# A change to a kernel

A Trainium2 kernel in raw Bass. Each change is traced through the code before it is run; then its result is given, and at the end why.

## The inputs

From the reference program:

~~~python
kernel_name = 'mk_early_fusion_d1_tok_img768_r4_755968'
~~~

The reference program's inputs, by name, type and shape:

~~~text
x: float32 [32, 64, 64, 3]
txt: float32 [32, 32, 192]
L0_tok_W: float32 [768, 192]
L0_tok_b: float32 [192]
L0_tok_pos_emb: float32 [16, 192]
L0_attn_Wq: float32 [192, 192]
L0_attn_bq: float32 [192]
L0_attn_Wk: float32 [192, 192]
L0_attn_bk: float32 [192]
L0_attn_Wv: float32 [192, 192]
L0_attn_bv: float32 [192]
L0_attn_Wo: float32 [192, 192]
L0_attn_bo: float32 [192]
L0_ffn_gate_w: float32 [8, 192]
L0_ffn_w13: float32 [8, 1024, 192]
L0_ffn_w2: float32 [8, 192, 512]
L0_ffn_norm_w: float32 [8, 192]
~~~

## The kernel

This version passes the check below. Parts that the changes do not touch are left out, as marked.

~~~python
from contextlib import ExitStack
import numpy as np
import concourse.bass as bass
from concourse import mybir
F32 = mybir.dt.float32
F32R = mybir.dt.float32r
BF16 = mybir.dt.bfloat16
U32 = mybir.dt.uint32
ALU = mybir.AluOpType
ACT = mybir.ActivationFunctionType
AX = mybir.AxisListType
P = 128
B, IMG, PATCH, CH = 32, 64, 16, 3
NPATCH = (IMG // PATCH) ** 2
PDIM = PATCH * PATCH * CH
PK = PDIM // P
NTXT = 32
S = NPATCH + NTXT
D = 192
D0, D1 = P, D - P
VW = 2 * D + 8
HEADS, HD = 12, 16
HG = HEADS // 4
NS = B // 2
GROUPS = 4
TPG = 3
HALF = 64
N = B * S
NT = N // P
GT = TPG * P
# ... lines 31 to 39 left out
assert CAP == 480 and N == 1536 and GT == 8 * S and NT == GROUPS * TPG
def shape_constants():
    c = {}
    half = D // 2
    inv = (1.0 / np.float32(10000.0) ** (np.arange(half, dtype=np.float32) * np.float32(2.0) / np.float32(D))).astype(np.float32)
    ang = (np.arange(S, dtype=np.float32)[:, None] * inv[None, :]).astype(np.float32)
    cos, sin = np.cos(ang), np.sin(ang)
    rope = np.zeros((P, TPG, 2, half), np.float32)
    pairs = np.concatenate([head_at(c) * (HD // 2) + np.arange(HD // 2) for c in range(HEADS)])
    for t in range(TPG):
        place = (t * P + np.arange(P)) % S
        rope[:, t, 0] = cos[place][:, pairs]
        rope[:, t, 1] = sin[place][:, pairs]
    c["rope"] = rope.reshape(P, -1)
    mask = np.zeros((P, S), np.float32)
    causal = np.where(np.tril(np.ones((S, S), bool)), 0.0, -1.0e30).astype(np.float32)
    for lo in (0, HALF):
        mask[lo:lo + S] = causal
    c["mask"] = mask
    experts = np.tile(np.arange(E, dtype=np.float32), (P, 1))
    power = np.full((P, TPG), -0.5, np.float32)
    ids = (np.arange(NT)[None, :] * P + np.arange(P)[:, None]).astype(np.float32)
    spare = (N + np.arange(E * CAP) // E).reshape(P, SPP).astype(np.float32)
# ... lines 63 to 68 stand in the diff
SPARE0 = IDS0 + NT
SMALL = SPARE0 + SPP
def head_at(place):
    g, r, j = place // 4, place // 2 % 2, place % 2
    return r * (HEADS // 2) + 2 * g + j
# ... lines 74 to 83 stand in the diff
def tile_of_slot(i):
    return (2 * S * i + 2 * S - 1) // P
def last_slot_of_tile(T):
    return (P * T + P - 1) // (2 * S)
BATCHES = [(0, 1, 2), (3, 4, 5), (6, 7), (8,), (9,), (10,), (11,)]
NB = len(BATCHES)
def slot_of_route(n):
    return slot_of_projection(BATCHES[n][-1])
def slot_of_dispatch(T):
# ... lines 93 to 99 stand in the diff
            return ctx.enter_context(nc.sbuf_tensor(name, shape, dt))
        def sem(name):
# ... lines 102 to 107 stand in the diff
        maskb_sb = sb("maskb_sb", [P, HEADS // 2, S], BF16)
        small_sb = sb("small_sb", [P, SMALL])
        orderf_sb = sb("orderf_sb", [P, P])
# ... lines 111 to 113 left out
        patch_sb = sb("patch_sb", [P, PK, B * NPATCH])
        posb_sb = sb("posb_sb", [P, D])
        tokb_sb = sb("tokb_sb", [P, D])
        ptok_sb = sb("ptok_sb", [P, GROUPS, D])
# ... lines 118 to 124 left out
        h_all = sb("h_all", [P, NT, D])
# ... lines 126 to 131 left out
        xT0 = sb("xT0", [P, GT])
        xT1 = sb("xT1", [D1 + 1, GT])
# ... lines 134 to 136 left out
        qT = sb("qT", [P, HG, GT + NPATCH])
        kbd = sb("kbd", [P, HG, 2, GT])
        vbd = sb("vbd", [P, 2, 2, HEADS // 2, 2, HD + 1])
        sm = sb("sm", [P, HEADS * S])
# ... lines 141 to 145 left out
        oT0 = sb("oT0", [P, GT])
        oT1 = sb("oT1", [D1 + 1, GT])
# ... lines 148 to 190 left out
        scores_ps = ctx.enter_context(nc.psum_tensor("banks01", [P, 2, 512], F32))
        bank = [scores_ps[:, 0, :], scores_ps[:, 1, :]]
        bank += [ctx.enter_context(nc.psum_tensor(f"bank{i}", [P, 512], F32)) for i in range(2, 8)]
        v_ps = bank[5][:, 0:D]
        xt0_ps, xt1_ps = bank[5][:, D:D + P], bank[5][0:D1, D + P:D + 2 * P]
        ow = HEADS * (HD + 1)
        pv_ps = bank[6][:, 0:ow]
        ot0_ps, ot1_ps = bank[6][:, ow:ow + P], bank[6][0:D1, ow + P:ow + 2 * P]
        proj_ps, gate_ps = bank[7][:, 0:D], bank[7][:, D:D + E]
        p0 = 2 * D
# ... lines 201 to 214 stand in the diff
        s_pe_tok = sem("patch_product"); s_posum = sem("pos_bias_sum"); s_ptok = sem("patch_tokens_ready")
        s_idle = sem("idle_operand_ready"); s_pre = sem("vector_pre_step"); s_ones = sem("constants_set")
        s_order = sem("order_bf16"); s_maskb = sem("mask_bf16")
        s_stats = sem("statistics1"); s_var1 = sem("variance1_ready"); s_rstd1 = sem("rstd1_ready"); s_std1 = sem("std1_ready")
        s_xn = sem("xn_ready"); s_xt = sem("xn_turned"); s_xT = sem("xT_ready")
        s_qkp = sem("qk_product"); s_vp = sem("v_product"); s_rsum = sem("rope_parts"); s_rope = sem("qk_product_read"); s_qk = sem("qk_ready")
        s_v = sem("v_ready"); s_qkt = sem("qk_turned"); s_qkT = sem("qkT_ready")
        s_sc = sem("scores"); s_sh = sem("scores_shifted"); s_exp = sem("exp_ready")
        s_pt = sem("probs_turned"); s_pT = sem("pT_ready"); s_mx = sem("maximum_ready")
        s_pv = sem("values_product"); s_rden = sem("denominator_ready"); s_att = sem("attention_ready")
        s_ot = sem("attention_turned"); s_oT = sem("oT_ready"); s_proj = sem("projection")
        s_res = sem("residual_added"); s_st2 = sem("statistics2"); s_mv2 = sem("mean_variance2")
        s_var2 = sem("variance2_ready"); s_rstd2 = sem("rstd2_ready"); s_x2 = sem("x2_ready")
        s_avg = sem("mean_weights_set"); s_mean = sem("gate_column_means"); s_gc = sem("gate_centred")
        s_wog = sem("wo_times_gate"); s_wogc = sem("wo_times_gate_copied")
        s_lg = sem("logits_ready"); s_top = sem("logits_sorted"); s_choice = sem("choice_ready")
        s_chosen = sem("chosen_ready"); s_diff = sem("logit_gap"); s_ratio = sem("ratio_ready")
        s_hot = sem("hot_ready"); s_hots = sem("hots_ready"); s_pos = sem("positions"); s_slot = sem("slot_ready")
        s_posr = sem("positions_read"); s_pk = sem("position_picked"); s_gapu = sem("logit_gap_unscaled")
        s_wsum = sem("second_weight_spread"); s_wone = sem("weights_unscaled"); s_w = sem("weights_in_rows")
        s_total = sem("weight_total"); s_first = sem("first_weight"); s_disp = sem("slots_written")
        s_raw = sem("w13_in"); s_w2 = [sem("w2_in_even"), sem("w2_in_odd")]; s_nw = sem("norm_w_in")
        s_zs = [sem("slots_in_even"), sem("slots_in_odd")]
        s_zn = sem("z_scaled"); s_zt = sem("z_turned"); s_zh = sem("z_high"); s_z = sem("z_ready")
        s_wh = sem("weights_high"); s_wl = sem("weights_rest")
        s_up = sem("up_product"); s_silu = sem("silu_ready"); s_hT = sem("hidden_ready")
        s_down = sem("down_product"); s_yx = sem("y_plus_x"); s_yw = sem("y_weighted")
        s_tok = sem("token_index"); s_add = sem("added")
        block = ctx.enter_context(nc.Block())
        h_by_group = h_all[:, :, :].rearrange("p (g t) d -> p g t d", t=TPG)
        def load_text(eng, groups, done):
            pieces = []
            for b in range(8):
                lo = b * S + NPATCH
                while lo < (b + 1) * S:
                    hi = min((b + 1) * S, lo // P * P + P)
                    pieces.append((lo // P, lo % P, b, lo - b * S - NPATCH, hi - lo))
                    lo = hi
# ... lines 253 to 274 stand in the diff
            sp.dma_start(wot1_sb[:, :], wot[P:D, :]).then_inc(s_wo, 16)
            sp.dma_start(orderf_sb[:, :], order).then_inc(s_order_in, 16)
            def place(groups, done):
                for b in range(8):
                    t, at = divmod(b * S, P)
                    sp.dma_start(h_by_group[at:at + NPATCH, groups, t, :],
                                 ptok_sb[b * NPATCH:(b + 1) * NPATCH, groups, :]).then_inc(done, 16)
            sp.wait_ge(s_ptok, 2)
            place(slice(1, 2), s_place1)
            sp.wait_ge(s_ptok, 4)
            place(slice(2, 4), s_place23)
            sp.wait_ge(s_zero, 1)
            sp.dma_start(out[N:N + CAP, :].rearrange("(c p) d -> p c d", p=CR),
                         zero_sb[0:CR, 0:CC, 0:D]).then_inc(s_h_out, 16)
            sp.dma_start(nw0_sb[:, :], normw[0:P, :]).then_inc(s_nw, 16)
            for lo in (0, D1):
                sp.dma_start(nw1_sb[lo:lo + D1, :], normw[P:D, :]).then_inc(s_nw, 16)
            def load_w13(e):
                sp.dma_start(rawa_sb[:, :], w13[bass.ds(e * D, P), :]).then_inc(s_raw, 16)
                for lo in (0, D1):
                    sp.dma_start(rawb_sb[lo:lo + D1, :], w13[bass.ds(e * D + P, D1), :]).then_inc(s_raw, 16)
            def load_w2(e, par):
                sp.dma_start(w2_sb[:, par, :, :],
                             w2[bass.ds(e * H, H), :].rearrange("(m p) d -> p m d", p=P)).then_inc(s_w2[par], 16)
            def load_slots(e, par):
                sp.dma_start(zs[:, par, :, :].unsqueeze(2),
# ... lines 301 to 305 left out
            def residual(tiles):
                sp.wait_ge(s_res, tiles.stop)
                sp.dma_start(ho[:, tiles, :], h_all[:, tiles, :]).then_inc(s_h_out, 16)
            for g in range(GROUPS - 1):
                residual(slice(TPG * g, TPG * (g + 1)))
            sp.wait_ge(s_disp, 16 + 32 * NT)
            load_slots(0, 0)
            load_slots(1, 1)
            residual(slice(NT - TPG, NT))
            sp.wait_ge(s_wl, 2)
            load_w13(1)
            with sp.Fori(1, E // 2) as pair:
                for par in range(2):
                    e = pair * 2
                    sp.wait_ge(s_wl, 2 * (e + par))
                    load_w13(e + par)
                    sp.wait_ge(s_down, 2 * (e + (par - 1)))
                    load_w2(e + par, par)
                    sp.wait_ge(s_yw, CC * (e + (par - 1)))
                    sp.wait_ge(s_tok, e + (par - 1))
                    load_slots(e + par, par)
        @block.tensor
        def _(pe):
            def stay_warm(n, b=0):
                for _ in range(n):
                    pe.matmul(bank[b][:, :], idle_sb[:, 0:P], idle_sb[:, :], start=True, stop=True)
            done = {"v": 0, "turned": 0, "positions": 0}
            def gate_means():
                pe.wait_ge(s_avg, 1)
                pe.wait_ge(s_wqkv, 32)
                pe.matmul(mean_ps, sm[:, 0:P], wqkv0_sb[:, 2 * D:VW], start=True, stop=False)
                pe.matmul(mean_ps, sm[0:D1, 0:P], wqkv1_sb[0:D1, 2 * D:VW], start=False, stop=True).then_inc(s_mean, 1)
# ... lines 338 to 343 left out
            def patch_product(g):
                if g == 1:
                    pe.wait_ge(s_patch_rest, 16)
                if g == 3:
                    pe.wait_ge(s_ptok, 2)
                for k in range(PK):
                    mm = pe.matmul(token_ps[g], patch_sb[:, k, g * P:(g + 1) * P], tokw_sb[:, k, :],
                                   start=(k == 0), stop=(k == PK - 1))
                mm.then_inc(s_pe_tok, 1)
            def turn_xn(T):
                pe.wait_ge(s_xn, T + 1)
                if T >= 1:
                    pe.wait_ge(s_xT, T)
                if done["v"]:
                    pe.wait_ge(s_v, 2 * done["v"])
                done["turned"] += 1
                pe.transpose(xt0_ps, xn[:, T % 2, 0:D0], ident_sb[:, :])
                pe.transpose(xt1_ps, xn[:, T % 2, D0:D], ident_sb[:, :]).then_inc(s_xt, 1)
            def qk_product(T):
                cols = slice(T % TPG * P, (T % TPG + 1) * P)
                pe.wait_ge(s_xT, T + 1)
                if T >= 1:
                    pe.wait_ge(s_rope, T)
                pe.matmul(bank[4][:, 0:VW], xT0[:, cols], wqkv0_sb[:, 0:VW], start=True, stop=False)
                pe.matmul(bank[4][:, 0:VW], xT1[:, cols], wqkv1_sb[:, 0:VW], start=False, stop=True).then_inc(s_qkp, 1)
            def turn_qk(T):
                for r in (1, 0):
                    pe.wait_ge(s_qk, 2 * T + 2 - r)
                    if T >= 1:
                        pe.wait_ge(s_qkT, 5 * T if r == 0 else 5 * T - 1)
                    for g in range(HG):
                        mm = pe.transpose(bank[2 + r][:, g * P:(g + 1) * P],
                                          qk[:, r, 4 * g:4 * g + 4, :].rearrange("p a b -> p (a b)"), ident_sb[:, :])
                    mm.then_inc(s_qkt, 1)
            def v_product(i):
                assert done["turned"] > tile_of_slot(i)
                pe.wait_ge(s_xT, done["turned"])
# ... lines 381 to 391 left out
            def scores(i):
# ... lines 393 to 400 left out
                for g in range(HG):
                    for two in range(2):
                        lo, at = two * HALF, (2 * (i % 4) + two) * S
                        for r in range(2):
                            half = slice(r * HALF, (r + 1) * HALF)
                            o = bank[r][lo:lo + HALF, g * 2 * S:(g + 1) * 2 * S]
                            mm = pe.matmul(o.rearrange("p (j k) -> p j k", k=S), qT[half, g, at:at + HALF],
                                           kbd[half, g, :, at:at + S], start=False, stop=(g == HG - 1))
                mm.then_inc(s_sc, 1)
            def turn_probs(i):
                pe.wait_ge(s_exp, i + 1)
                for p in range(HEADS // 2):
                    mm = pe.transpose(bank[p // 3][:, (p % 3) * P:(p % 3 + 1) * P],
                                      pr[:, 2 * p:2 * p + 2, :].rearrange("p a b -> p (a b)"), ident_sb[:, :])
                    if p % 3 == 2:
                        mm.then_inc(s_pt, 1)
            def values(i):
                pe.wait_ge(s_pT, 2 * (i + 1))
                pe.wait_ge(s_v, 2 * (i + 1))
                if i == 0:
                    pe.wait_ge(s_ptok, 4)
                if i >= 1:
                    pe.wait_ge(s_oT, i)
                for p in range(HEADS // 2):
                    for two in range(2):
                        lo = two * HALF
                        w = 2 * (HD + 1)
                        mm = pe.matmul(pv_ps[lo:lo + HALF, p * w:(p + 1) * w],
                                       pT[:, i % 2, p, lo:lo + HALF],
                                       vbd[:, i % 2, two, p, :, :].rearrange("p a b -> p (a b)"),
# ... lines 431 to 436 left out
            def project(T):
                cols = slice(T % TPG * P, (T % TPG + 1) * P)
# ... lines 439 to 441 left out
                if done["positions"]:
                    pe.wait_ge(s_posr, min(2, done["positions"]))
                pe.matmul(bank[7][:, 0:D + E], oT0[:, cols], wo0_sb[:, :], start=True, stop=False)
                pe.matmul(bank[7][:, 0:D + E], oT1[:, cols], wo1_sb[:, :], start=False, stop=True).then_inc(s_proj, 1)
            def positions(n):
# ... lines 447 to 459 left out
                done["positions"] += 1
                mm.then_inc(s_pos, 1)
            pe.wait_ge(s_idle, 1)
            stay_warm(11)
# ... lines 464 to 487 stand in the diff
                if i < NS:
                    if i == 0:
                        pe.wait_ge(s_maskb, 1)
                        pe.wait_ge(s_ptok, 1)
# ... lines 492 to 497 left out
                if i + 1 < NS:
                    v_product(i + 1)
                if i >= 1:
                    if i == NS:
                        stay_warm(1, 2)
# ... lines 503 to 522 stand in the diff
                for T in range(NT):
                    if slot_of_projection(T) == i:
# ... lines 525 to 530 stand in the diff
            stay_warm(3, 2)
            positions(NB - 1)
            def turn(e, par):
                for n, (zn, wide) in enumerate(((zn0, "c d -> c d"), (zn1, "c a d -> c (a d)"))):
                    pe.wait_ge(s_zn, 2 * e + (n + 1))
                    for c in range(CC):
                        mm = pe.transpose(bank[4 + n][:, c * CR:(c + 1) * CR], zn[:, c].rearrange(wide),
                                          ident_sb[0:CR, 0:CR])
                    mm.then_inc(s_zt, 1)
            def expert(e, e0, par, more):
                pe.wait_ge(s_wl, 2 * (e + 1))
                pe.wait_ge(s_zh, 2 * e + 1)
                for m in range(MH):
# ... lines 544 to 546 left out
                    for r in range(2):
                        cols = slice(r * H + m * P, r * H + (m + 1) * P)
                        o = bank[q + r][:, 0:CAP]
# ... lines 550 to 562 left out
                if not more:
                    pe.wait_ge(s_yx, 2 * e)
                    for c, parts in ((0, (0, 1, 2)), (1, (0,)), (0, (3,)), (1, (1, 2, 3)),
# ... lines 566 to 570 left out
                        for m in parts:
                            mm = pe.matmul(bank[LAST_BANKS[c]][0:CR, 0:D], hT[:, m, c * CR:(c + 1) * CR],
# ... lines 573 to 576 left out
                for c, parts in ((0, (0, 1, 2)), (2, (0, 1, 2)), (0, (3,)), (2, (3,)),
# ... lines 578 to 584 left out
                    for m in parts:
                        mm = pe.matmul(bank[6 + c // 2][0:CR, (c % 2) * D:(c % 2 + 1) * D],
# ... lines 587 to 591 left out
            stay_warm(8)
            pe.wait_ge(s_disp, 16 + 32 * NT)
            stay_warm(10)
# ... lines 595 to 598 left out
                expert(pair * 2, 2, 0, True)
                expert(pair * 2 + 1, 3, 1, True)
            expert(E - 2, E - 2, 0, True)
# ... lines 602 to 615 stand in the diff
                act.wait_ge(s_xt, T + 1)
                if g >= 1:
                    act.wait_ge(s_qkp, T - TPG + 1)
                    act.wait_ge(s_vp, 4 * (g - 1) + 2 + t)
                act.copy(xT0[:, cols], xt0_ps)
                act.copy(xT1[0:D1, cols], xt1_ps).then_inc(s_xT, 1)
            def copy_k(T, js):
                t, g = T % TPG, T // TPG
                act.wait_ge(s_qkt, 2 * T + 1)
                if g >= 1:
                    act.wait_ge(s_sc, 4 * (g - 1) + 2 + t)
                for j in js:
                    act.copy(kbd[32 * j:32 * j + 32, :, j % 2, t * P:(t + 1) * P],
                             bank[3][32 * j:32 * j + 32, 0:HG * P].rearrange("p (g k) -> p g k", g=HG)).then_inc(s_qkT, 1)
            def copy_q(T):
                t = T % TPG
                act.wait_ge(s_qkt, 2 * T + 2)
                act.copy(qT[:, :, t * P:(t + 1) * P],
                         bank[2][:, 0:HG * P].rearrange("p (g k) -> p g k", g=HG)).then_inc(s_qkT, 1)
            def copy_v(i):
# ... lines 636 to 638 left out
                for odd in range(2):
                    lo = odd * HALF
                    act.copy(vbd[lo:lo + S, i % 2, :, :, odd, 0:HD],
                             v_ps[lo:lo + S, :].rearrange("p (b a d) -> p b a d", b=2, d=HD)).then_inc(s_v, 1)
            def exponential(i):
# ... lines 644 to 646 left out
                act.activation(pr[:, :, 0:S], sm[:, :].rearrange("p (h k) -> p h k", k=S), ACT.Exp,
                               scale=HD ** -0.5).then_inc(s_exp, 1)
            def copy_pT(i):
                for r in range(2):
# ... lines 651 to 653 left out
                    act.copy(pT[:, i % 2, 3 * r:3 * r + 3, :].rearrange("p a b -> p (a b)"),
                             bank[r][:, 0:3 * P]).then_inc(s_pT, 1)
            def copy_oT(i):
# ... lines 657 to 660 left out
                for o, ps, n in ((oT0, ot0_ps, P), (oT1, ot1_ps, D1)):
                    ins = act.copy(o[0:n, j * 2 * S:(j + 1) * 2 * S].rearrange("p (b s) -> p b s", b=2),
                                   ps.rearrange("p (b s) -> p b s", b=2)[:, :, 0:S])
                ins.then_inc(s_oT, 1)
            def ratios(n):
                tl = slice(BATCHES[n][0], BATCHES[n][-1] + 1)
                act.wait_ge(s_diff, n + 1)
# ... lines 668 to 678 stand in the diff
                if i < NS:
                    exponential(i)
                if i + 1 < NS:
# ... lines 682 to 688 left out
                    act.copy(wo1_sb[:, D:D + E], wog1_ps).then_inc(s_wogc, 1)
                if i < NS:
                    copy_pT(i)
# ... lines 692 to 698 stand in the diff
            ratios(NB - 2)
            ratios(NB - 1)
            def prepare(e, e0, par):
# ... lines 702 to 704 left out
                act.mul(z0h[:, par, :], bank[4][:, 0:CAP], nw0_sb[:, bass.ds(e, 1)]).then_inc(s_zh, 1)
                act.wait_ge(s_zt, 2 * e + 2)
                act.mul(z1[:, par, :], bank[5][:, 0:CAP], nw1_sb[:, bass.ds(e, 1)]).then_inc(s_zh, 1)
# ... lines 708 to 711 left out
            def expert(e, e0, par, more):
                for m in range(MH):
# ... lines 714 to 716 left out
                    act.activation(sg[:, m % 2, :], bank[2 * (m % 2)][:, 0:CAP], ACT.Silu).then_inc(s_silu, 1)
# ... lines 718 to 739 left out
        def _(dve):
            dve.memset(idle_sb[:, :], 0.0).then_inc(s_idle, 1)
            dve.memset(vbd[:, :, :, :, :, :], 0.0).then_inc(s_pre, 1)
# ... lines 743 to 745 left out
            dve.memset(qT[:, :, GT:GT + NPATCH], 0.0)
            dve.memset(pr[:, :, :], 0.0)
            dve.memset(every_sb[:, :], 1.0)
# ... lines 749 to 755 stand in the diff
            def patch_tokens(g):
                dve.wait_ge(s_pe_tok, g + 1)
# ... lines 758 to 765 stand in the diff
                if T == 2 * TPG:
                    dve.wait_ge(s_place23, 128)
                dve.bn_stats(stats[:, T, :], h_all[:, T, :]).then_inc(s_stats, 1)
                dve.wait_ge(s_stats, 2 * T + 1)
                dve.bn_aggr(mv[:, T, :], stats[:, T, :]).then_inc(s_stats, 1)
                dve.wait_ge(s_stats, 2 * T + 2)
                dve.tensor_scalar(ve1[:, T:T + 1], mv[:, T, 1:2], LN_EPS, None, ALU.add).then_inc(s_var1, 1)
            def norm1(T):
                dve.wait_ge(s_rstd1, T + 1)
                if T >= 2:
                    dve.wait_ge(s_xt, T - 1)
                dve.tensor_scalar(xn[:, T % 2, :], h_all[:, T, :], mv[:, T, 0:1], rstd1[:, T:T + 1],
                                  ALU.subtract, ALU.mult).then_inc(s_xn, 1)
                dve.reciprocal(std1[:, T:T + 1], rstd1[:, T:T + 1]).then_inc(s_std1, 1)
            def rope_parts(T):
                t = T % TPG
                dve.wait_ge(s_qkp, T + 1)
                if T >= 1:
                    dve.wait_ge(s_qk, 2 * T)
                q4 = bank[4][:, 0:2 * D].rearrange("p (r n two) -> p r n two", r=2, two=2)
                rc4 = rc[:, :].rearrange("p (r n two) -> p r n two", r=2, two=2)
                rs4 = rs[:, :].rearrange("p (r n two) -> p r n two", r=2, two=2)
                cos = rope_sb[:, t, 0, :].unsqueeze(1)
                sin = rope_sb[:, t, 1, :].unsqueeze(1).to_broadcast([P, 2, D // 2])
                dve.tensor_tensor(rc4, q4, cos.unsqueeze(3).to_broadcast([P, 2, D // 2, 2]), ALU.mult)
                dve.scalar_tensor_tensor(rs4[:, :, :, 0], q4[:, :, :, 1], -1.0, sin, ALU.mult, ALU.mult)
                dve.tensor_tensor(rs4[:, :, :, 1], q4[:, :, :, 0], sin, ALU.mult).then_inc(s_rsum, 1)
                dve.wait_ge(s_std1, T + 1)
                dve.tensor_scalar(gx[:, T, :], bank[4][:, 2 * D:VW], std1[:, T:T + 1], None,
                                  ALU.mult).then_inc(s_rope, 1)
            def shift(i):
# ... lines 797 to 799 left out
                sc = scores_ps[:, :, 0:HEADS // 2 * S].rearrange("p r (h k) -> p r h k", k=S)
# ... lines 801 to 803 left out
                dve.tensor_tensor(sm[:, :].rearrange("p (r h k) -> p r h k", r=2, k=S), sc,
                                  mx2.unsqueeze(3).to_broadcast([P, 2, HEADS // 2, S]), ALU.subtract).then_inc(s_sh, 1)
            def attention(i):
                dve.wait_ge(s_pv, i + 1)
                o4 = pv_ps.rearrange("p (h d) -> p h d", h=HEADS)
                dve.reciprocal(rden[:, :], o4[:, :, HD]).then_inc(s_rden, 1)
# ... lines 810 to 812 left out
                dve.tensor_tensor(att[:, :].rearrange("p (h d) -> p h d", h=HEADS), o4[:, :, 0:HD],
                                  rden[:, :].unsqueeze(2).to_broadcast([P, HEADS, HD]),
                                  ALU.mult).then_inc(s_att, 1)
            def residual(T):
                dve.wait_ge(s_proj, T + 1)
                dve.tensor_tensor(lg[:, T, :], gate_ps, gx[:, T, :], ALU.add).then_inc(s_lg, 1)
                dve.tensor_tensor(h_all[:, T, :], proj_ps, h_all[:, T, :], ALU.add).then_inc(s_res, 1)
# ... lines 820 to 822 left out
                dve.bn_stats(st2[:, T, :], h_all[:, T, :]).then_inc(s_st2, 1)
# ... lines 824 to 829 left out
                dve.tensor_scalar(ve2[:, T, 1:2], mv2[:, T, 1:2], 1.0 + RMS_EPS / 4, LN_EPS * RMS_EPS / 4,
                                  ALU.mult, ALU.add).then_inc(s_var2, 1)
            def norm2(T):
# ... lines 833 to 835 left out
                dve.tensor_scalar(rows[:, T, 0:D], h_all[:, T, :], mv2[:, T, 0:1], rstd2[:, T, 0:1],
                                  ALU.subtract, ALU.mult).then_inc(s_x2, 1)
            def route1(n):
# ... lines 839 to 848 left out
                dve.tensor_tensor(hots[:, lo:hi, :], hot[:, lo:hi, 0, :], hot[:, lo:hi, 1, :],
                                  ALU.add).then_inc(s_hots, 1)
# ... lines 851 to 855 left out
            def weights(n):
                lo, hi, nt = BATCHES[n][0], BATCHES[n][-1] + 1, len(BATCHES[n])
                dve.wait_ge(s_ratio, n + 1)
                dve.tensor_scalar(total[:, lo:hi], ratio[:, lo:hi], 1.0, None, ALU.add).then_inc(s_total, 1)
                if nt == 1:
                    dve.scalar_tensor_tensor(wone[:, lo, :], hot[:, lo, 1, :], ratio[:, lo:hi], hot[:, lo, 0, :],
                                             ALU.mult, ALU.add).then_inc(s_wone, 1)
# ... lines 863 to 874 left out
                dve.tensor_tensor(wone[:, lo:hi, :], wsum[:, lo:hi, :], hot[:, lo:hi, 0, :], ALU.add).then_inc(s_wone, 1)
# ... lines 876 to 879 left out
            def route2(n):
# ... lines 881 to 886 left out
                dve.tensor_reduce(pk[:, lo:hi, :].rearrange("p a b -> p (a b)"),
                                  posk[:, lo:hi, :, :].rearrange("p a b e -> p (a b) e"),
                                  AX.X, ALU.add).then_inc(s_pk, 1)
                dve.wait_ge(s_pk, n + 1)
# ... lines 891 to 926 stand in the diff
                        route2(n)
                for T in range(NT):
                    if slot_of_projection(T) + 1 == i:
                        norm2(T)
# ... lines 931 to 937 stand in the diff
                    norm1(TPG)
                for n in range(NB - 1):
                    if slot_of_route(n) + 1 == i:
# ... lines 941 to 947 left out
                for T in range(TPG + 1, NT):
                    if slot_of_first_transposes(T) == i + 1:
                        statistics1(T)
# ... lines 951 to 971 left out
            def z_rest(e, par):
                dve.wait_ge(s_zh, 2 * e + 1)
                dve.scalar_tensor_tensor(z0l[:, par, :], bank[4][:, 0:CAP], nw0_sb[:, bass.ds(e, 1)],
# ... lines 975 to 977 left out
                dve.scalar_tensor_tensor(low, bank[5][D1:P, 0:CAP], nw1_sb[D1:P, bass.ds(e, 1)],
                                         low.bitcast(F32), ALU.mult, ALU.subtract).then_inc(s_z, 1)
            def expert(e, e0, par, more):
                for m in range(MH):
# ... lines 982 to 984 left out
                    dve.tensor_tensor(hT[:, m, :], sg[:, m % 2, :], bank[2 * (m % 2) + 1][:, 0:CAP],
# ... lines 986 to 992 left out
                else:
                    for c in range(CC):
# ... lines 995 to 997 left out
                        dve.tensor_tensor(yx[:, c, :], bank[LAST_BANKS[c]][0:CR, 0:D], zs[:, par, c, 0:D],
                                          ALU.add).then_inc(s_yx, 1)
                    return
                for r in range(2):
# ... lines 1002 to 1004 left out
                    dve.tensor_tensor(yx[:, 2 * r:2 * r + 2, :],
                                      bank[6 + r][0:CR, 0:2 * D].rearrange("p (a d) -> p a d", a=2),
                                      zs[:, par, 2 * r:2 * r + 2, 0:D], ALU.add).then_inc(s_yx, 1)
# ... lines 1008 to 1015 left out
                expert(pair * 2 + 1, 3, 1, True)
            expert(E - 2, E - 2, 0, True)
            expert(E - 1, E - 1, 1, False)
# ... lines 1019 to 1024 stand in the diff
                pool.wait_ge(s_var1, T + 1)
                pool.tensor_tensor(rstd1[:, T:T + 1], ve1[:, T:T + 1], small_sb[:, POW0:POW0 + 1],
                                   ALU.pow).then_inc(s_rstd1, 1)
# ... lines 1028 to 1030 left out
            def rope_sums(T):
                pool.wait_ge(s_rsum, T + 1)
                if T >= 1:
                    pool.wait_ge(s_qkt, 2 * T)
                for r in (1, 0):
                    pool.tensor_tensor(qk[:, r, :, 0:HD],
                                       rc[:, r * D:(r + 1) * D].rearrange("p (h d) -> p h d", d=HD),
                                       rs[:, r * D:(r + 1) * D].rearrange("p (h d) -> p h d", d=HD),
                                       ALU.add).then_inc(s_qk, 1)
            def dispatch(T):
# ... lines 1041 to 1044 left out
                for k in range(2):
                    pool.indirect_dma_start(
                        out=slots, out_offset=bass.IndirectOffsetOnAxis(ap=slot[:, T, k:k + 1], axis=0),
                        in_=rows[:, T, :], in_offset=None,
# ... lines 1049 to 1059 stand in the diff
                if i == 1:
                    pool.wait_ge(s_zero, 1)
                    pool.wait_ge(s_place1, 128)
                    pool.wait_ge(s_place23, 128)
                    pool.dma_start(slots.rearrange("(p r) c -> p r c", p=P), zero_sb[:, :, :]).then_inc(s_disp, 16)
                for T in range(NT - 1):
                    if slot_of_dispatch(T) == i:
# ... lines 1067 to 1073 stand in the diff
                    if slot_of_projection(T) == i:
                        rstd_second(T)
                for T in range(TPG + 1, NT):
                    if slot_of_first_transposes(T) == i + 1:
                        rstd_first(T)
            dispatch(NT - 1)
            pool.wait_ge(s_h_out, 16 * (1 + GROUPS))
            for e in range(E):
# ... lines 1082 to 1084 left out
                for c in range(CC):
                    pool.wait_ge(s_yw, CC * e + c + 1)
                    pool.indirect_dma_start(
                        out=out, out_offset=bass.IndirectOffsetOnAxis(ap=tok[:, e, c:c + 1], axis=0),
                        in_=yw[:, c, :], in_offset=None,
# ... lines 1090 to 1096 stand in the diff
    import concourse.bacc as bacc
    from concourse.bass_utils import run_bass_kernel_spmd
    g = IMG // PATCH
    a = {k: np.asarray(v) for k, v in locals().copy().items() if isinstance(v, np.ndarray) or hasattr(v, "dtype")}
# ... lines 1101 to 1107 stand in the diff
        "tokb": np.tile(a["L0_tok_b"][None, :], (P, 1)),
        "tokw": a["L0_tok_W"].reshape(PK, P, D).transpose(1, 0, 2),
        "wqkv": np.concatenate([
            np.concatenate([a["L0_attn_Wq"][:, by_place], a["L0_attn_Wk"][:, by_place], a["L0_ffn_gate_w"].T,
                            a["L0_attn_Wv"][:, by_parity]], axis=1),
            np.concatenate([a["L0_attn_bq"][by_place], a["L0_attn_bk"][by_place], np.zeros(E, np.float32),
                            a["L0_attn_bv"][by_parity]])[None, :]], axis=0),
        "wo": np.concatenate([a["L0_attn_Wo"], a["L0_attn_bo"][None, :]], axis=0),
        "wot": np.concatenate([a["L0_attn_Wo"], a["L0_attn_bo"][None, :]], axis=0).T,
        "w13": a["L0_ffn_w13"].transpose(0, 2, 1).reshape(E * D, 2 * H),
        "w2": a["L0_ffn_w2"].transpose(0, 2, 1).reshape(E * H, D),
# ... lines 1119 to 1123 left out
    for name in _INS:
        arr = np.ascontiguousarray(arrays[name])
# ... lines 1126 to 1130 left out
    return got[:N].reshape(B, S, D)
~~~

## The check

Each version is built for the chip and then run in the instruction-level simulator with its race detector on. The run must end, and the outputs must be finite and agree with the reference within bounds. A version can fail by a data race, a semaphore race, a deadlock, NaN or inf, wrong values, a read of memory that it has not written, or a refusal by the build. The simulator fills memory that was never written with NaN and refuses most reads of bytes that still belong to an earlier tile.

## Change 1, to the kernel above

~~~diff
--- before.py
+++ after.py
@@ -63,6 +63,11 @@
     c["small"] = np.concatenate([experts, power, ids, spare], axis=1)
     c["order"] = (np.arange(P)[:, None] < np.arange(P)[None, :]).astype(np.float32)
     c["ident"] = np.eye(P, dtype=np.float32)
+    sel = np.zeros((P, TPG, P), np.float32)
+    for n in range(GT):
+        if n % S < NPATCH:
+            sel[n // S * NPATCH + n % S, n // P, n % P] = 1.0
+    c["sel"] = sel.reshape(P, -1)
     return c
 EXP0, POW0 = 0, E
 IDS0 = POW0 + TPG
@@ -74,10 +79,10 @@
 def slot_of_first_transposes(T):
     return 4 * (T // TPG - 1) + T % TPG
 def slot_of_qk_product(T):
-    return max(0, 4 * (T // TPG - 1) + 1 + T % TPG)
+    return 4 * (T // TPG - 1) + 1 + T % TPG
 def slot_of_qk_transposes(T):
     if T < TPG:
-        return T - 1
+        return T - 2
     return 4 * (T // TPG - 1) + 2 + T % TPG
 def slot_of_projection(T):
     return 4 * (T // TPG) + 2 + T % TPG
@@ -93,7 +98,7 @@
     n = [T in b for b in BATCHES].index(True)
     return min(NS, slot_of_route(n) + 2 + BATCHES[n].index(T) + (T == 8))
 def build(nc, patches, txt, posb, tokb, tokw, wqkv, wo, wot, w13, w2, normw,
-          rope, mask, small, order, ident, out):
+          rope, mask, small, order, ident, sel, text0, out):
     slots = nc.dram_tensor("slots", (E * CAP, ROW), F32, kind="Internal").ap()
     with ExitStack() as ctx:
         def sb(name, shape, dt=F32):
@@ -102,6 +107,7 @@
             return ctx.enter_context(nc.semaphore(name))
         idle_sb = sb("idle_sb", [P, 512], BF16)
         ident_sb = sb("ident_sb", [P, P])
+        sel_sb = sb("sel_sb", [P, TPG, P])
         identb_sb = sb("identb_sb", [P, P], BF16)
         rope_sb = sb("rope_sb", [P, TPG, 2, D // 2])
         mask_sb = sb("mask_sb", [P, S])
@@ -201,14 +207,15 @@
         pos_ps = [bank[7][:, p0:p0 + TPG * E]] * 2 + [bank[4][:, 0:TPG * E]] * (NB - 2)
         mean_ps = bank[7][:, p0:p0 + E]
         wog0_ps, wog1_ps = bank[7][:, p0:p0 + E], bank[7][0:D1 + 1, p0 + E:p0 + 2 * E]
+        first_ps = [bank[4][:, 0:D], bank[1][:, 0:D], bank[3][:, 0:D]]
         token_ps = [bank[0][:, 0:D], bank[6][:, 0:D], bank[7][:, 0:D], bank[6][:, 0:D]]
         s_patch = sem("patch_in"); s_tokw = sem("tokw_in"); s_posb = sem("posb_in")
         s_ident = sem("ident_in"); s_rope_in = sem("rope_in"); s_mask = sem("mask_in"); s_order_in = sem("order_in")
         s_wqkv = sem("wqkv_in"); s_wo = sem("wo_in"); s_small = sem("small_in")
-        s_txt = [sem(f"txt_in_tile{t}") for t in range(TPG)]
+        s_text0 = sem("text_in_group0"); s_sel_in = sem("selection_in")
+        s_sel = sem("patch_tokens_selected"); s_h0 = sem("tokens_of_group0"); s_kbd0 = sem("kbd_cleared")
         s_txt_rest = sem("txt_in_other_groups")
         s_patch_rest = sem("other_patches_in")
-        s_place = [sem(f"patch_tokens_placed_tile{t}") for t in range(TPG)]
         s_place1 = sem("patch_tokens_placed_group1"); s_place23 = sem("patch_tokens_placed_groups2and3")
         s_h_out = sem("h_out")
         s_zero = sem("zero_ready"); s_zeroed = sem("rows_zeroed")
@@ -253,22 +260,23 @@
             assert [sum(p[0] == t for p in pieces) for t in range(TPG)] == [3, 3, 3]
             for t, at, b, s0, n in pieces:
                 eng.dma_start(h_by_group[at:at + n, groups, t, :],
-                              txt.rearrange("(g b) s d -> b s g d", b=8)[b, s0:s0 + n, groups, :]).then_inc(done[t], 16)
+                              txt.rearrange("(g b) s d -> b s g d", b=8)[b, s0:s0 + n, groups, :]).then_inc(done, 16)
         @block.sync
         def _(sp):
             sp.dma_start(tokw_sb[:, :, :], tokw).then_inc(s_tokw, 16)
             sp.dma_start(patch_sb[:, :, 0:P], patches[:, :, 0:P]).then_inc(s_patch, 16)
+            sp.dma_start(sel_sb[:, :, :], sel.rearrange("p (t m) -> p t m", t=TPG)).then_inc(s_sel_in, 16)
             sp.dma_start(posb_sb[:, :], posb).then_inc(s_posb, 16)
             sp.dma_start(tokb_sb[:, :], tokb).then_inc(s_posb, 16)
+            sp.dma_start(h_all[:, 0:TPG, :], text0).then_inc(s_text0, 16)
             sp.dma_start(small_sb[:, :], small).then_inc(s_small, 16)
             sp.dma_start(ident_sb[:, :], ident).then_inc(s_ident, 16)
             sp.dma_start(wqkv0_sb[:, :], wqkv[0:P, :]).then_inc(s_wqkv, 16)
             sp.dma_start(wqkv1_sb[:, :], wqkv[P:D + 1, :]).then_inc(s_wqkv, 16)
             sp.dma_start(rope_sb[:, :, :, :], rope.rearrange("p (t r n) -> p t r n", t=TPG, r=2)).then_inc(s_rope_in, 16)
             sp.dma_start(mask_sb[:, :], mask).then_inc(s_mask, 16)
-            sp.wait_ge(s_place[0], 48)
             sp.dma_start(patch_sb[:, :, P:4 * P], patches[:, :, P:4 * P]).then_inc(s_patch_rest, 16)
-            load_text(sp, slice(1, GROUPS), [s_txt_rest] * TPG)
+            load_text(sp, slice(1, GROUPS), s_txt_rest)
             sp.dma_start(wo0_sb[:, 0:D], wo[0:P, :]).then_inc(s_wo, 16)
             sp.dma_start(wo1_sb[:, 0:D], wo[P:D + 1, :]).then_inc(s_wo, 16)
             sp.dma_start(wot0_sb[:, :], wot[0:P, :]).then_inc(s_wo, 16)
@@ -464,24 +472,28 @@
             pe.wait_ge(s_tokw, 16)
             pe.wait_ge(s_patch, 16)
             patch_product(0)
+            stay_warm(2)
+            pe.wait_ge(s_ptok, 1)
+            pe.wait_ge(s_sel_in, 16)
+            for t in range(TPG):
+                pe.matmul(first_ps[t], sel_sb[:, t, :], ptok_sb[:, 0, :], start=True, stop=True).then_inc(s_sel, 1)
+            gate_means()
+            stay_warm(5)
             pe.wait_ge(s_ident, 16)
-            pe.wait_ge(s_ptok, 1)
-            stay_warm(4)
-            gate_means()
-            stay_warm(4)
-            pe.wait_ge(s_place[0], 48)
-            stay_warm(5)
             turn_xn(0)
+            stay_warm(2)
+            turn_xn(1)
             pe.wait_ge(s_ones, 1)
             pe.wait_ge(s_gc, 2)
             qk_product(0)
             v_product(0)
-            turn_xn(1)
-            patch_product(1)
-            turn_qk(0)
             qk_product(1)
             turn_xn(2)
-            patch_product(2)
+            pe.wait_ge(s_h0, 3)
+            turn_qk(0)
+            patch_product(1)
+            qk_product(2)
+            turn_qk(1)
             for i in range(NS + 1):
                 if i >= 1:
                     values(i - 1)
@@ -503,20 +515,15 @@
                     turn_attention(i - 1)
                     if i == NS:
                         stay_warm(1, 2)
-                for T in range(1, NT):
+                for T in range(2, NT):
                     if slot_of_qk_transposes(T) == i:
                         turn_qk(T)
-                for T in range(2, NT):
+                for T in range(TPG, NT):
                     if slot_of_qk_product(T) == i:
                         qk_product(T)
                 if i == 0:
+                    patch_product(2)
                     patch_product(3)
-                if i == NS - 1:
-                    stay_warm(4, 2)
-                if i < NS:
-                    turn_probs(i)
-                if i == NS - 1:
-                    stay_warm(3, 2)
                 if i == 1:
                     pe.wait_ge(s_ptok, 3)
                     wo_times_gate()
@@ -525,6 +532,12 @@
                         if T == 0:
                             pe.wait_ge(s_wogc, 2)
                         project(T)
+                if i == NS - 1:
+                    stay_warm(4, 2)
+                if i < NS:
+                    turn_probs(i)
+                if i == NS - 1:
+                    stay_warm(3, 2)
                 for T in range(TPG, NT):
                     if slot_of_first_transposes(T) == i:
                         turn_xn(T)
@@ -602,14 +615,8 @@
             expert(E - 1, E - 1, 1, False)
         @block.scalar
         def _(act):
-            load_text(act, slice(0, 1), s_txt)
             act.wait_ge(s_idle, 1)
             act.activation(mx[:, 0:1], idle_sb[:, 0:1], ACT.Exp)
-            act.wait_ge(s_ptok, 1)
-            for b in range(8):
-                t, at = divmod(b * S, P)
-                act.dma_start(h_all[at:at + NPATCH, t, :],
-                              ptok_sb[b * NPATCH:(b + 1) * NPATCH, 0, :]).then_inc(s_place[t], 16)
             def copy_xT(T):
                 t, g = T % TPG, T // TPG
                 cols = slice(t * P, (t + 1) * P)
@@ -668,11 +675,14 @@
                 act.activation(ratio[:, tl], gapd[:, tl], ACT.Exp).then_inc(s_ratio, 1)
             act.wait_ge(s_ones, 1)
             copy_xT(0)
+            copy_xT(1)
             copy_v(0)
-            copy_xT(1)
+            copy_xT(2)
+            act.wait_ge(s_kbd0, 1)
             copy_k(0, range(4))
             copy_q(0)
-            copy_xT(2)
+            copy_k(1, range(4))
+            copy_q(1)
             for i in range(NS + 1):
                 if i >= 1:
                     copy_oT(i - 1)
@@ -692,7 +702,7 @@
                 for T in range(TPG, NT):
                     if slot_of_first_transposes(T) == i:
                         copy_xT(T)
-                for T in range(1, NT):
+                for T in range(2, NT):
                     if slot_of_qk_transposes(T) == i:
                         copy_k(T, range(4))
                         copy_q(T)
@@ -749,7 +759,7 @@
             dve.memset(sm[:, 0:P], 1.0 / D).then_inc(s_avg, 1)
             dve.wait_ge(s_pre, 1)
             dve.memset(vbd[0:HALF, :, :, :, 0, HD:HD + 1], 1.0)
-            dve.memset(vbd[HALF:P, :, :, :, 1, HD:HD + 1], 1.0)
+            dve.memset(vbd[HALF:P, :, :, :, 1, HD:HD + 1], 1.0).then_inc(s_ones, 1)
             dve.wait_ge(s_posb, 32)
             dve.tensor_tensor(posb_sb[:, :], posb_sb[:, :], tokb_sb[:, :], ALU.add).then_inc(s_posum, 1)
             dve.wait_ge(s_posum, 1)
@@ -758,8 +768,11 @@
                 dve.tensor_tensor(ptok_sb[:, g, :], token_ps[g], posb_sb[:, :], ALU.add).then_inc(s_ptok, 1)
             def statistics1(T):
                 if T < TPG:
-                    dve.wait_ge(s_txt[T], 48)
-                    dve.wait_ge(s_place[T], 48 if T < 2 else 32)
+                    dve.wait_ge(s_sel, T + 1)
+                    if T == 0:
+                        dve.wait_ge(s_text0, 16)
+                    dve.tensor_tensor(h_all[:, T, :], first_ps[T], h_all[:, T, :], ALU.add).then_inc(s_h0, 1)
+                    dve.wait_ge(s_h0, T + 1)
                 if T == TPG:
                     dve.wait_ge(s_txt_rest, 16 * 9)
                     dve.wait_ge(s_place1, 128)
@@ -891,36 +904,36 @@
                 dve.scalar_tensor_tensor(slot[:, lo:hi, :], pk[:, lo:hi, :], float(E), chosen[:, lo:hi, :],
                                          ALU.mult, ALU.add).then_inc(s_slot, 1)
             patch_tokens(0)
-            dve.memset(kbd[:, :, :, :], 0.0).then_inc(s_ones, 1)
             statistics1(0)
+            statistics1(1)
+            norm1(0)
+            statistics1(2)
+            norm1(1)
             dve.wait_ge(s_mean, 1)
             dve.tensor_tensor(wqkv0_sb[:, 2 * D:VW], wqkv0_sb[:, 2 * D:VW], mean_ps, ALU.subtract).then_inc(s_gc, 1)
             dve.tensor_tensor(wqkv1_sb[0:D1, 2 * D:VW], wqkv1_sb[0:D1, 2 * D:VW], mean_ps[0:D1, :],
                               ALU.subtract).then_inc(s_gc, 1)
+            norm1(2)
             dve.wait_ge(s_ident, 16)
             dve.wait_ge(s_mask, 16)
             dve.tensor_copy(identb_sb[:, :], ident_sb[:, :])
             dve.tensor_copy(maskb_sb[:, :, :], mask_sb[:, :].unsqueeze(1).to_broadcast([P, HEADS // 2, S])).then_inc(s_maskb, 1)
-            norm1(0)
-            statistics1(1)
-            norm1(1)
             dve.wait_ge(s_rope_in, 16)
             rope_parts(0)
-            statistics1(2)
+            rope_parts(1)
             patch_tokens(1)
-            norm1(2)
-            rope_parts(1)
-            patch_tokens(2)
+            rope_parts(2)
             for i in range(NS + 1):
                 if i >= 1:
                     attention(i - 1)
                 if i < NS:
                     shift(i)
                 if i == 0:
-                    patch_tokens(3)
+                    patch_tokens(2)
                     dve.wait_ge(s_order_in, 16)
                     dve.tensor_copy(order_sb[:, :], orderf_sb[:, :]).then_inc(s_order, 1)
                     statistics1(TPG)
+                    patch_tokens(3)
                 for n in range(NB - 1):
                     if slot_of_route(n) + 1 == i:
                         logit_gap(n)
@@ -931,7 +944,7 @@
                 for T in range(TPG + 1, NT):
                     if slot_of_first_transposes(T) == i:
                         norm1(T)
-                for T in range(2, NT):
+                for T in range(TPG, NT):
                     if slot_of_qk_product(T) == i:
                         rope_parts(T)
                 if i == 0:
@@ -1019,6 +1032,7 @@
         @block.gpsimd
         def _(pool):
             pool.memset(zero_sb[:, :, :], 0.0).then_inc(s_zeroed, 1)
+            pool.memset(kbd[:, :, :, :], 0.0).then_inc(s_kbd0, 1)
             pool.wait_ge(s_small, 16)
             pool.tensor_copy(rows[:, :, ID_COL], small_sb[:, IDS0:IDS0 + NT])
             def rstd_first(T):
@@ -1049,11 +1063,12 @@
                         bounds_check=E * CAP - 1, oob_is_err=False).then_inc(s_disp, 16)
             rstd_first(0)
             rstd_first(1)
+            rstd_first(2)
             rope_sums(0)
-            rstd_first(2)
             pool.wait_ge(s_zeroed, 1)
             pool.tensor_copy(zero_sb[:, :, ID_COL], small_sb[:, SPARE0:SPARE0 + SPP]).then_inc(s_zero, 1)
             rope_sums(1)
+            rope_sums(2)
             for i in range(NS + 1):
                 if i == 0:
                     rstd_first(TPG)
@@ -1067,7 +1082,7 @@
                         if T == 0:
                             pool.wait_ge(s_disp, 16)
                         dispatch(T)
-                for T in range(2, NT):
+                for T in range(TPG, NT):
                     if slot_of_qk_product(T) == i:
                         rope_sums(T)
                 for T in range(NT):
@@ -1090,7 +1105,7 @@
                         bounds_check=N + CAP - 1, oob_is_err=True, compute_op=ALU.add).then_inc(s_add, 16)
             pool.wait_ge(s_add, 64 * E)
 _INS = ["patches", "txt", "posb", "tokb", "tokw", "wqkv", "wo", "wot", "w13", "w2", "normw",
-        "rope", "mask", "small", "order", "ident"]
+        "rope", "mask", "small", "order", "ident", "sel", "text0"]
 def kernel(x, txt, L0_tok_W, L0_tok_b, L0_tok_pos_emb, L0_attn_Wq, L0_attn_bq, L0_attn_Wk, L0_attn_bk,
            L0_attn_Wv, L0_attn_bv, L0_attn_Wo, L0_attn_bo, L0_ffn_gate_w, L0_ffn_w13, L0_ffn_w2,
            L0_ffn_norm_w):
@@ -1101,7 +1116,10 @@
     flat = a["x"].reshape(B, g, PATCH, g, PATCH, CH).transpose(2, 4, 5, 0, 1, 3).reshape(PK, P, B * NPATCH)
     by_place = np.concatenate([head_at(c) * HD + np.arange(HD) for c in range(HEADS)])
     by_parity = np.arange(D).reshape(HEADS // 2, 2, HD).transpose(1, 0, 2).reshape(-1)
+    text0 = np.zeros((8, S, D), np.float32)
+    text0[:, NPATCH:] = a["txt"][:8]
     arrays = {
+        "text0": text0.reshape(TPG, P, D).transpose(1, 0, 2),
         "patches": flat.transpose(1, 0, 2),
         "txt": a["txt"],
         "posb": np.tile(a["L0_tok_pos_emb"], (P // NPATCH, 1)),
~~~

### Trace

1. Hunks in order.
   - Host constant `sel` [P, 3*P].
   - `slot_of_qk_product` loses its clamp; `slot_of_qk_transposes` gives T-2 for T<3.
   - `build` takes `sel, text0`; new `sel_sb` (1536 bytes a partition).
   - New `first_ps` in banks 4, 1 and 3; new `s_text0, s_sel_in, s_sel, s_h0, s_kbd0`; `s_txt` and `s_place` lists removed.
   - `load_text` takes one semaphore. SP loads `sel_sb` and `h_all[:, 0:3]`, and loses `wait_ge(s_place[0], 48)`.
   - PE prologue: two warm-ups right after `patch_product(0)`, three selection matmuls, reordered turns and products.
   - PE loop: `patch_product(2)` enters slot 0, and `project` precedes `turn_probs`.
   - ACT: group 0 text load and placement DMAs removed; copies reordered.
   - DVE: `s_ones` moves to the vbd memset; `statistics1` adds `first_ps`; order changed.
   - Pool: memset of `kbd` with `s_kbd0`; rope sums reordered.
   - Host: `text0`, `_INS`.

2. Host side. For n=0, `sel[0, 0, 0]=1`. For n=383, 383%48=47, which is at least 16, so no entry. The last patch token is n=351: row 7*16+15=127, tile 2, column 95. `text0` holds zeros at the 16 patch places and text elsewhere, and 8*48=384=3*128 rows. Its [P,3,D] layout matches `h_all[:, 0:TPG, :]`. `_INS` and the `build` arguments both end in `ident, sel, text0`. Values and shapes agree.

3. Selection matmuls: `first_ps[t]` = sel[:,t,:].T @ `ptok_sb[:, 0, :]`, K=128, N=192. The PE waits on `s_ptok` 1 and `s_sel_in` 16 first. The output of 768 bytes fits one bank, all in fp32, so both operands are written and legal.

4. Do later PE writes hit unread `first_ps`?
   - Bank 4: `qk_product(0)` follows `turn_xn(0)`, which waits on `s_xn` 1. DVE gives that in `norm1(0)`, after its wait on `s_h0` 1.
   - Bank 3: `turn_qk(0)` stands after `pe.wait_ge(s_h0, 3)`.
   - Bank 1: its first later use is in slot 0, also after that wait.
   
   All three are closed. The add of `first_ps` in `statistics1` also waits on `s_text0` 16 before using `h_all`, and `wait_ge(s_h0, T + 1)` precedes `bn_stats`.

5. Warm-ups. `stay_warm(n, b=0)` runs `pe.matmul(bank[b][:, :], idle_sb[:, 0:P], idle_sb[:, :], start=True, stop=True)`: bank 0, columns 0 to 511, all 128 partitions. The new prologue reads `patch_product(0)`, `stay_warm(2)`, `pe.wait_ge(s_ptok, 1)`. Where does `patch_product(0)` write? `token_ps[0]` is `bank[0][:, 0:D]`, the same bank, columns 0 to 191.

6. Who reads those columns? DVE `patch_tokens(0)`: `wait_ge(s_pe_tok, 1)`, then `tensor_tensor(ptok_sb[:, 0, :], token_ps[0], posb_sb, ALU.add).then_inc(s_ptok, 1)`. The increment of `s_pe_tok` rides the last of six matmuls of the product. The two warm-ups carry no wait between them and that increment, so the DVE read and the PE write of bank 0 start from the same point. The only edge back is `s_ptok` 1, and it is waited on after the warm-ups.

7. Does the old code have the same overlap? There `wait_ge(s_ptok, 1)` stood in front of `stay_warm(4)`. The change moved two warm-ups to the other side of the wait. PE order does put the warm-ups after the product, but says nothing about the DVE read. Could DVE be ordered before them some other way? Their idle operand was ready at `s_idle`, set before the first `stay_warm(11)`, and nothing else from DVE is waited on before them. If DVE is late, `posb_sb` being still in flight, it reads zeros in place of the product. If it is prompt, both engines are in one bank × quadrant, which the Trainium skill's page on PSUM calls a collision that the hardware does not arbitrate. Neither schedule orders the pair.

8. Remaining prologue, for a cycle.
   - PE: turn 0; turn 1 needs `s_xn` 2 and `s_xT` 1; qk 0; v 0 needs `s_xT` 2.
   - ACT gives copies 0 and 1, then v.
   - DVE `norm1(2)` waits on `s_xt` 1, and its gate subtraction on `s_mean`, which `gate_means` gives before the turns.
   - `qk_product(1)` waits on `s_rope` 1 from `rope_parts(0)`.
   - `turn_qk(0)` needs `s_qk` 2 from Pool.
   
   `rope_parts(1)` needs `s_qk` 2, Pool's `rope_sums(1)` needs `s_qkt` 2, and `turn_qk(1)` needs `s_qk` 4 and `s_qkT` 4 and 5, which `copy_k(0)` and `copy_q(0)` supply. No cycle here.

9. Slot 0: `turn_qk(2)` waits on `s_qkT` 9 and 10, given after `copy_k(1)` and `copy_q(1)`, and on `s_qk` 6 from `rope_sums(2)`. `patch_product(3)` reuses bank 6 after `s_ptok` 2. DVE takes `patch_tokens(2)`, then `statistics1(3)`, whose `s_place1` SP gives after `s_ptok` 2, then `patch_tokens(3)`. `values(0)` in slot 1 waits on `s_ptok` 4. The order is consistent.

10. kbd: Pool zeroes it, and ACT waits on `s_kbd0` 1 before `copy_k(0)`. `s_ones` 1 now means the vbd ones, and ACT still waits on it before `copy_v(0)`. The removed `s_place[0]` wait on SP only delayed loads into `patch_sb` columns 128 and up and other groups of `h_all`; these are disjoint from group 0. `project` moved ahead of `turn_probs` needs `oT`, whose copy depends on the attention of the slot before; parts of its waits are in left-out lines.

11. Weighing: data, counts and the new banks close. The unordered pair on bank 0 in steps 5 to 7 stands on every schedule and sits at the very start, before any value could be compared at the output. Wrong tokens would be its consequence, but the race detector should meet the access pair first. The forecast is a data race between the warm-up matmuls and `patch_tokens(0)`.

Verdict before the run: it fails with a data race (chance of passing: 4 in 100).

### Result

The version failed with a data race.

~~~text
PsumBankConflict: PSUM bank conflict (core 0): DVE READ(banks01) and the earlier PE WRITE(banks01) both use PSUM bank 0, partitions 0-31, and nothing orders them: the earlier instruction is PE instruction #19 and engine DVE is only synchronized with PE instructions through #17.
Prior Instruction I-230 :  PE Matmult out=[dt.float32@banks01_set:[[1024, 128], [1, 512]]] in=[dt.bfloat16@idle_sb_set:[[512, 128], [1, 512]], dt.bfloat16@idle_sb_set:[[512, 128], [1, 128]]] start_tensor_calc=True stop_tensor_calc=True tile_size=(128, 128) tile_position=(0, 0) 
Current Instruction I-2799 : DVE TensorTensor wait:S[patch_product]>=1 out=[dt.float32@ptok_sb_set:[[768, 128], [1, 192]]] in=[dt.float32@banks01_set:[[1024, 128], [1, 192]], dt.float32@posb_sb_set:[[192, 128], [1, 192]]] op=AluOpType.add  update:S[patch_tokens_ready]++1
~~~

## Trying a fix

Steps 5 to 7 found this. Eleven warm-ups plus six product matmuls make the #17 that `s_pe_tok` covers; #18 and #19 are `stay_warm(2)` on bank 0, which I-2799, `patch_tokens(0)`, reads. Bank 2, idle until `turn_qk(0)`, keeps them before the wait.

~~~diff
--- before.py
+++ after.py
@@ -473,5 +473,5 @@
             pe.wait_ge(s_patch, 16)
             patch_product(0)
-            stay_warm(2)
+            stay_warm(2, 2)
             pe.wait_ge(s_ptok, 1)
             pe.wait_ge(s_sel_in, 16)
~~~

The two warm-ups now write bank 2, which no printed prologue line reads before `turn_qk(0)`, itself later in PE order, so they cannot meet `patch_tokens(0)`. The other prologue warm-ups follow `pe.wait_ge(s_ptok, 1)` and may stay on bank 0. No count or allocation changes. The remaining risk is a second fault in the reordered prologue or slot 0 that this early race hid, likely in left-out waits. Chance of passing: 82 in 100.

The patched version passed the check.

The run confirms that moving `stay_warm(2)` to bank 2 cures the fault, with no wait added and nothing given up; the patched version was not run on a chip. It also shows that the other reorderings pass together; no run tested one alone. The forecast says "The other prologue warm-ups follow `pe.wait_ge(s_ptok, 1)`", but `stay_warm(11)` stands before it and before `patch_product(0)`. The remaining two follow it. No other place needs mending.

## Why change 1 failed

The rule comes from the Trainium skill's page on PSUM: accesses by two engines to one bank × quadrant have to be ordered. Before the change, `pe.wait_ge(s_ptok, 1)` stood before each warm-up that followed the product. The page says such an overlap raises `PSUM_COLLISION` and mostly gives the reader wrong data, so a chip is exposed too.

The trace in hindsight. The forecast was right, and for the right cause. Steps 5 to 7 decided it.

Recounts that hold: in step 2, n=351 gives row 127 and column 95; PK=6 gives the six matmuls of step 6; `turn_qk(1)` needs `s_qkT` 4 and 5 (step 8), and `turn_qk(2)` needs 9 and 10 (step 9).

Step 10 says too little of the removed `s_place[0]` wait: it also stood in front of the later SP loads, such as those of `wo`, `wot` and `order`. They write tiles of their own, so the verdict does not change. Step 10 also left the moved `project` partly on left-out lines. The patched version keeps that move and the other reorderings of steps 8 to 10, so within the simulator those doubts are settled; it settles nothing about the chip.

To carry over. When dummy matmuls are moved across a semaphore wait, check which PSUM bank they write, a default argument included, and whether each access by another engine to that bank × quadrant is still ordered before or after them.
